# A change to a kernel

A Trainium2 kernel in raw Bass. Each change is traced through the code before it is run; then its result is given, and at the end why.

## The inputs

From the reference program:

~~~python
kernel_name = 'mk_xattn_seq_d1_seqx_r4_64a91f'
~~~

The reference program's inputs, by name, type and shape:

~~~text
x: float32 [16, 112, 320]
ctx_2048: float32 [16, 375, 512]
fside_S_0: float32 [112]
L0_xattn_W_q: float32 [320, 320]
L0_xattn_W_k: float32 [512, 320]
L0_xattn_W_v: float32 [512, 320]
L0_xattn_W_k_ip: float32 [512, 320]
L0_xattn_W_v_ip: float32 [512, 320]
L0_xattn_W_out: float32 [320, 320]
L0_xattn_b_out: float32 [320]
~~~

## The kernel

This version passes the check below. Parts that the changes do not touch are left out, as marked.

~~~python
import concourse.bass as bass
from concourse import mybir
from concourse.alu_op_type import AluOpType as ALU
from contextlib import ExitStack
F32 = mybir.dt.float32
F16 = mybir.dt.float16
ACT = mybir.ActivationFunctionType
AX = mybir.AxisListType
B, S, C = 16, 112, 320
T, E = 375, 512
NIP = 4
TX = T - NIP
H = 20
DH = C // H
P = 128
EC = E // P
CC = (C + P - 1) // P
CR = C - (CC - 1) * P
TC = T // 3
NT = 3
TROWS = [min(TC, TX - i * TC) for i in range(NT)]
NG = C // 32
HH = H // 2
VW = DH + 1 + NIP
OW = HH * 2 * VW
HALF_W = OW + HH * NIP
EPS = 1e-12
SEM_SCALE = 0.5
# ... lines 29 to 40 stand in the diff
    return P if j < CC - 1 else CR
class Batch:
    def __init__(self, n, odd, pair):
        self.n, self.odd, self.pair = n, odd, pair
    def next(self):
        return Batch(self.n + 1, 1 - self.odd, self.pair + self.odd)
    def last(self):
        return Batch(self.n - 1, 1 - self.odd, self.pair - (1 - self.odd))
def build(nc, x, ctx, mask, w_q, w_k, w_v, w_k_ip, w_v_ip, w_out, b_out, out):
    scratch = nc.dram_tensor("v_ip_scratch", (B * NIP, C), F32, kind="Internal").ap()
    stack = ExitStack()
    with stack:
        def sb(name, shape, dt=F32):
            return stack.enter_context(nc.sbuf_tensor(name, shape, dt))
        def ps(name, shape):
            return stack.enter_context(nc.psum_tensor(name, shape, F32))
# ... lines 57 to 62 stand in the diff
        mask_sb = sb("mask_sb", [S, 1])
        bias_sb = sb("bias_sb", [S, C])
        wq_sb = sb("wq_sb", [P, CC, CC * P])
        wo_sb = sb("wo_sb", [P, CC, C])
        w_raw = sb("w_raw", [P, EC, 4, C])
        w_hi = sb("w_hi", [P, EC, 2, C], F16)
        w_lo = sb("w_lo", [P, EC, 2, C], F16)
        ip_rows = sb("ip_rows", [B * NIP, E])
        ip_sq = sb("ip_sq", [B * NIP, E])
        ip_norm = sb("ip_norm", [B * NIP, 4])
        minus_half = sb("minus_half", [P, H])
        ip_diag = sb("ip_diag", [B * NIP, B * NIP])
        ip_inv = sb("ip_inv", [S, B * NIP])
        ip_T = sb("ip_T", [P, EC, B * NIP])
# ... lines 77 to 79 left out
        vip_rows = sb("vip_rows", [B * NIP, C])
        vip_diag = sb("vip_diag", [H * NIP, B, C])
# ... lines 82 to 104 stand in the diff
        vals = sb("vals", [S, H, VW])
        rsum = sb("rsum", [S, H])
        nrm = sb("nrm", [S, 4, H])
# ... lines 108 to 112 left out
        text_out = sb("text_out", [S, C])
# ... lines 114 to 116 left out
        ps_score = [ps(f"ps_score{i}", [P, 512]) for i in range(2)]
        ps_pT = ps("ps_pT", [P, 512])
        ps_gram = [ps(f"ps_gram{i}", [P, 512]) for i in range(2)]
        ps_val = ps("ps_val", [P, 512])
        ps_prep = ps("ps_prep", [P, 512])
        ps_fin = ps("ps_fin", [P, 512])
        s_w = [sem(f"s_w{i}") for i in range(4)]
# ... lines 124 to 145 stand in the diff
                eng.wait_ge(s, value)
        def all_batches(eng, body, tail):
            pairs = B // 2
            body(Batch(0, 0, 0), True, False)
            body(Batch(1, 1, 0), True, True)
            with eng.Fori(1, pairs - 1) as i:
                body(Batch(2 * i, 0, i), True, True)
                body(Batch(2 * i + 1, 1, i), True, True)
# ... lines 154 to 159 stand in the diff
                reached(sp, s_prep, NA * (a.n - 1) + PIECES_TEXT[-1] + 1)
                sp.dma_start(ctx_sb[:, :, :], ctx[a.n, :, :].rearrange("(c p) e -> p c e", p=TC)).then_inc(s_ctx, 16)
                reached(sp, s_prep, NA * (a.n - 1) + PIECE_X + 1)
                reached(sp, s_xbias, a.n)
                sp.dma_start(x_sb[:, 0:C], x[a.n, :, :]).then_inc(s_x, 16)
            def restack(dst, srcs, s):
                for quad_ in range(4):
                    ng = len(range(quad_, NG, 4))
                    for term, src in enumerate(srcs):
                        sp.dma_start(dst[32 * term:32 * term + 32, quad_::4], src[32 * quad_:32 * quad_ + 32, 0:ng]).then_inc(s, 16)
            def stack_kq(a):
                reached(sp, s_score, H * (a.n - 1))
                sp.wait_ge(s_prep_lo, NA * a.n + PIECES_K[-1] + 1)
# ... lines 173 to 204 stand in the diff
        def _(pool):
# ... lines 206 to 220 stand in the diff
            nc.gpsimd.memset(prob[:, :, TX:T], 0.0)
            for v in val:
# ... lines 223 to 229 stand in the diff
                pool.wait_ge(s_x, 16 * (a.n + 1))
                reached(pool, s_fin_ev, NF * (a.n - 1))
                nc.gpsimd.tensor_tensor(x_bias[a.odd][:, :], x_sb[:, 0:C], bias_sb[:, :], ALU.add).then_inc(s_xbias, 1)
                reached(pool, s_val, H * (a.n - 1))
                nc.gpsimd.tensor_copy(kip_st[a.odd][:, :, :], kip_all[:, :, bass.ds(a.n * NIP, NIP)]).then_inc(s_kip, 1)
# ... lines 235 to 262 stand in the diff
                n, total = 0, 3 * chunks
                for c in range(chunks):
                    for a, b_ in ((0, 0), (0, 1), (1, 0)):
                        last = nc.tensor.matmul(dst, parts_l(a, c), parts_r(b_, c), start=(n == 0), stop=(n == total - 1))
                        n += 1
# ... lines 268 to 280 stand in the diff
                    pe.wait_ge(s_x, 16 * (a.n + 1))
# ... lines 282 to 288 left out
                elif k == PIECE_Q:
                    for j in range(CC):
                        for c in range(CC):
                            last = nc.tensor.matmul(ps_prep[:, j * S:(j + 1) * S], wq_sb[0:channels(c), c, j * P:(j + 1) * P],
                                                    x_T[0:channels(c), c, :], start=(c == 0), stop=(c == CC - 1))
# ... lines 294 to 305 stand in the diff
                g = H * b.n + h
                if h == 0:
# ... lines 308 to 314 stand in the diff
                pe.wait_ge(s_prob, g + 1)
                reached(pe, s_pT_lo, g)
                for i in range(NT):
                    last = nc.tensor.transpose(ps_pT[0:TC, i * S:(i + 1) * S], prob[:, h % 4, i * TC:(i + 1) * TC],
                                               ident[0:S, 0:S])
                last.then_inc(s_pT, 1)
            def products(b, h):
                g = H * b.n + h
                if h == 0:
                    pe.wait_ge(s_prep_lo, NA * (b.n + 1))
                    pe.wait_ge(s_kip, b.n + 1)
# ... lines 326 to 346 stand in the diff
                if k == 0:
# ... lines 348 to 368 stand in the diff
                for e in range(EC):
# ... lines 370 to 392 stand in the diff
                        scores(b, h + 2)
# ... lines 394 to 404 left out
            def tail(b):
                for k in range(NF):
                    finish(b.last(), k)
# ... lines 408 to 414 stand in the diff
                    last = nc.scalar.activation(text_hi[:, :, i * TC:(i + 1) * TC],
# ... lines 416 to 418 left out
                elif k in PIECES_K:
# ... lines 420 to 423 left out
                    last = nc.scalar.activation(k_hi[0:m, j, :], ps_prep[0:m, 0:TX], ACT.Copy, scale=1.0 / W_UP)
# ... lines 425 to 443 stand in the diff
                    last = nc.scalar.activation(val[a.odd][0:m, i, :, 0:DH], ps_prep[0:m, 0:C].rearrange("p (h d) -> p h d", d=DH),
                                                ACT.Copy, scale=1.0 / W_UP)
                last.then_inc(s_prep_hi, 1)
# ... lines 447 to 460 stand in the diff
                    reached(act, s_text_out, b.n - 1)
                    reached(act, s_fin_arg, b.n - 1)
                nc.scalar.activation(half_sb[b.odd][:, half, :], ps_val[0:S, 0:HALF_W], ACT.Copy).then_inc(s_half, 1)
            def fin_exp(f):
                act.wait_ge(s_fin_arg, f.n + 1)
                reached(act, s_fprob, f.n)
                nc.scalar.activation(fexp[:, :, :], fused[:, :, :], ACT.Exp).then_inc(s_fin_exp, 1)
# ... lines 468 to 483 stand in the diff
                        probs_hi(b, h + 1)
                    elif prepare:
                        probs_hi(b.next(), 0)
                    if h + 2 < H:
# ... lines 488 to 500 stand in the diff
                store(b.last())
                act.wait_ge(s_store, 16 * B)
            all_batches(act, body, tail)
        @block.vector
# ... lines 505 to 511 stand in the diff
                    last = nc.vector.tensor_tensor(text_lo[:, :, i * TC:(i + 1) * TC],
# ... lines 513 to 521 left out
                    last = low_part(k_lo[0:m, j, :], ps_prep[0:m, 0:TX], 1.0 / W_UP, k_hi[0:m, j, :])
# ... lines 523 to 530 stand in the diff
                    if i == 0:
                        reached(dve, s_val, H * (a.n - 1))
# ... lines 533 to 541 stand in the diff
                    last = low_part(val[a.odd][0:m, i, :, VW:VW + DH], ps_prep[0:m, 0:C].rearrange("p (h d) -> p h d", d=DH),
                                    1.0 / W_UP, val[a.odd][0:m, i, :, 0:DH])
                last.then_inc(s_prep_lo, 1)
            def minimum(b, h):
                g = H * b.n + h
                dve.wait_ge(s_score, g + 1)
                reached(dve, s_prob, g - 3)
                nc.vector.tensor_reduce(low[:, h % 4:h % 4 + 1], ps_score[h % 2][0:S, 0:TX], AX.X, ALU.min).then_inc(s_low, 1)
# ... lines 550 to 561 stand in the diff
                ins.then_inc(s_chain, 1)
                dve.wait_ge(s_chain, FINAL_CHAIN * f.n + SETUP_CHAIN + k + 1)
            def soft(f, part):
                def over_ip(v):
                    return v.unsqueeze(2).to_broadcast([S, H, NIP])
                if part == 0:
                    dve.wait_ge(s_vals, f.n + 1)
                    dve.wait_ge(s_quad, H * (f.n + 1))
                    reached(dve, s_text_out, f.n)
# ... lines 571 to 579 stand in the diff
# ... lines 580 to 585 left out
                    nc.vector.tensor_tensor(fused[:, :, :], fused[:, :, :], over_ip(fmax[:, 0, :]), ALU.subtract).then_inc(s_fin_arg, 1)
                else:
# ... lines 588 to 592 left out
                    nc.vector.tensor_tensor(fprob[:, :, :], fexp[:, :, :], over_ip(fmax[:, 1, :]), ALU.mult).then_inc(s_fprob, 1)
            def finish(f, k):
                dve.wait_ge(s_fin, NF * f.n + k + 1)
                if k == 0:
                    last = nc.vector.tensor_copy(fprob_T[:, :], ps_fin[0:H * NIP, 0:S])
                elif k == 1:
                    dve.wait_ge(s_text_out, f.n + 1)
                    last = nc.vector.tensor_tensor(attn[:, 0:C], ps_fin[0:S, 0:C], text_out[:, :], ALU.add)
                elif k == 2:
                    last = nc.vector.tensor_copy(attn_T[:, :, :].rearrange("p c s -> p (c s)"), ps_fin[:, 0:CC * S])
                else:
# ... lines 604 to 624 stand in the diff
            last.then_inc(s_setup_ev, 1)
            dve.wait_ge(s_setup_ev, 2)
            for m, c0, c1 in ((P, 0, CC - 1), (CR, CC - 1, CC)):
# ... lines 628 to 664 stand in the diff
                for k in range(NF):
                    finish(b.last(), k)
# ... lines 667 to 683 left out
~~~

## The check

Each version is built for the chip and then run in the instruction-level simulator with its race detector on. The run must end, and the outputs must be finite and agree with the reference within bounds. A version can fail by a data race, a semaphore race, a deadlock, NaN or inf, wrong values, a read of memory that it has not written, or a refusal by the build. The simulator fills memory that was never written with NaN and refuses most reads of bytes that still belong to an earlier tile.

## Change 1, to the kernel above

~~~diff
--- before.py
+++ after.py
@@ -29,12 +29,19 @@
 W_UP = 64.0
 G_DOWN = 1.0 / 64.0
 Q_SCALE = DH ** -0.5
-NA = 14
-PIECES_TEXT, PIECE_X, PIECES_K, PIECE_Q, PIECES_G, PIECES_V = (0, 1, 2), 3, (4, 5, 6), 7, (8, 9, 10), (11, 12, 13)
-PREP_STEP = {0: 0, 1: 1, 2: 2, 3: 3, 4: 4, 5: 5, 6: 6, 7: 7, 9: 8, 10: 9, 12: 10, 13: 11, 15: 12, 16: 13}
+NA = 15
+PIECES_TEXT, PIECE_X, PIECES_K, PIECE_Q = (0, 1, 2), 3, (4, 5, 6), 7
+PIECES_G, PIECE_GT, PIECES_V = (8, 9, 10), 11, (12, 13, 14)
 NF = 4
-FINISH_STEP = {8: 0, 11: 1, 14: 2, 17: 3}
-SOFT_STEPS = (2, 4, 6)
+FINISH_STEP = {9: 0, 12: 1, 14: 2, 17: 3}
+PREP_STEP = {h: k for k, h in enumerate([h for h in range(19) if h not in FINISH_STEP])}
+VALS_STEP, NORM_STEP = 0, 1
+POW_STEPS = (2, 3, 4, 5)
+ARG_STEP, EXP_STEP, PROB_STEP = 6, 7, 8
+TEXT_OUT_STEP, READY_STEP = 8, 10
+POW_HEADS = H // len(POW_STEPS)
+SP_ = P
+TP = 3 * P
 FINAL_CHAIN = 11
 SETUP_CHAIN = 3
 def channels(j):
@@ -57,6 +64,7 @@
         def sem(name):
             return stack.enter_context(nc.semaphore(name))
         ident = sb("ident", [P, P])
+        ident_16 = sb("ident_16", [P, P], F16)
         ones = sb("ones", [64, S])
         head_rows = sb("head_rows", [P, 2, 4])
         q_mask = sb("q_mask", [P, 2])
@@ -82,23 +90,26 @@
         ctx_sb = sb("ctx_sb", [TC, NT, E])
         x_sb = sb("x_sb", [S, CC * P])
         x_bias = [sb(f"x_bias{i}", [S, C]) for i in range(2)]
-        text_hi = sb("text_hi", [P, EC, T], F16)
-        text_lo = sb("text_lo", [P, EC, T], F16)
+        text_hi = sb("text_hi", [P, EC, TP], F16)
+        text_lo = sb("text_lo", [P, EC, TP], F16)
         x_T = sb("x_T", [P, CC, S])
         k_hi = sb("k_hi", [P, CC, TX], F16)
         k_lo = sb("k_lo", [P, CC, TX], F16)
-        q_hi = sb("q_hi", [P, CC, 2, S], F16)
-        q_lo = sb("q_lo", [P, CC, 2, S], F16)
+        q_hi = sb("q_hi", [P, CC, 2, SP_], F16)
+        q_lo = sb("q_lo", [P, CC, 2, SP_], F16)
         k_st = [sb(f"k_st{i}", [P, NG, TX], F16) for i in range(2)]
-        q_st = [sb(f"q_st{i}", [P, NG, 2, S], F16) for i in range(2)]
+        q_st = [sb(f"q_st{i}", [P, NG, 2, SP_], F16) for i in range(2)]
         kip_st = [sb(f"kip_st{i}", [P, NG, NIP], F16) for i in range(2)]
         gram_hi = [sb(f"gram_hi{i}", [TC, NT, TX], F16) for i in range(2)]
         gram_lo = [sb(f"gram_lo{i}", [TC, NT, TX], F16) for i in range(2)]
+        gram_2hi = sb("gram_2hi", [TC, 2, TX], F16)
         val = [sb(f"val{i}", [TC, NT, H, 2 * VW], F16) for i in range(2)]
         low = sb("low", [S, 4])
         prob = sb("prob", [S, 4, T])
-        pT_hi = sb("pT_hi", [TC, 2, NT, S], F16)
-        pT_lo = sb("pT_lo", [TC, 2, NT, S], F16)
+        pT_hi = sb("pT_hi", [TC, 2, NT, SP_], F16)
+        pT_lo = sb("pT_lo", [TC, 2, NT, SP_], F16)
+        prob_16 = sb("prob_16", [S, 2, TX], F16)
+        dual = sb("dual", [S, 2, TX])
         quad_junk = sb("quad_junk", [S, 2, TX])
         quad = [sb(f"quad{i}", [S, H]) for i in range(2)]
         half_sb = [sb(f"half_sb{i}", [S, 2, HALF_W]) for i in range(2)]
@@ -124,22 +135,25 @@
         s_wq, s_wo, s_ip = sem("s_wq"), sem("s_wo"), sem("s_ip")
         s_small = sem("s_small")
         s_ctx, s_x = sem("s_ctx"), sem("s_x")
+        s_ctx0 = [sem(f"s_ctx0_{i}") for i in range(NT)]
         s_vip_out, s_vip_in = sem("s_vip_out"), sem("s_vip_in")
         s_kip_st = sem("s_kip_st")
         s_kst = [sem(f"s_kst{i}") for i in range(2)]
         s_qst = [sem(f"s_qst{i}") for i in range(2)]
         s_store = sem("s_store")
         s_zero, s_const, s_qmask, s_wsplit_hi, s_wsplit_lo = (sem(n) for n in ("s_zero", "s_const", "s_qmask", "s_wsplit_hi", "s_wsplit_lo"))
-        s_pool_set, s_dve_set = sem("s_pool_set"), sem("s_dve_set")
+        s_pool_set, s_fill, s_ipsq, s_ipdiag = sem("s_pool_set"), sem("s_fill"), sem("s_ipsq"), sem("s_ipdiag")
         s_setup_pe, s_setup_ev = sem("s_setup_pe"), sem("s_setup_ev")
         s_prep, s_prep_hi, s_prep_lo = sem("s_prep"), sem("s_prep_hi"), sem("s_prep_lo")
         s_xbias, s_kip = sem("s_xbias"), sem("s_kip")
         s_score, s_low, s_prob = sem("s_score"), sem("s_low"), sem("s_prob")
         s_pT, s_pT_hi, s_pT_lo = sem("s_pT"), sem("s_pT_hi"), sem("s_pT_lo")
+        s_prob_16, s_dual = sem("s_prob_16"), sem("s_dual")
         s_gram, s_val, s_quad, s_half = sem("s_gram"), sem("s_val"), sem("s_quad"), sem("s_half")
         s_vals, s_chain, s_n2, s_rn, s_rsum = sem("s_vals"), sem("s_chain"), sem("s_n2"), sem("s_rn"), sem("s_rsum")
         s_fin_arg, s_fin_exp, s_fprob = sem("s_fin_arg"), sem("s_fin_exp"), sem("s_fprob")
         s_text_out, s_fin, s_fin_ev = sem("s_text_out"), sem("s_fin"), sem("s_fin_ev")
+        SETUP_BANKS = (ps_prep, ps_gram[0], ps_gram[1])
         block = stack.enter_context(nc.Block())
         def reached(eng, s, value):
             if not (isinstance(value, int) and value <= 0):
@@ -154,6 +168,9 @@
             body(Batch(B - 2, 0, pairs - 1), True, True)
             body(Batch(B - 1, 1, pairs - 1), False, True)
             tail(Batch(B, 0, pairs))
+        def load_rows(eng, dst, src, s):
+            eng.dma_start(dst[:, 0:CC - 1, 0:C], src[0:(CC - 1) * P, :].rearrange("(c p) n -> p c n", p=P)).then_inc(s, 16)
+            eng.dma_start(dst[0:CR, CC - 1, 0:C], src[(CC - 1) * P:C, :]).then_inc(s, 16)
         @block.sync
         def _(sp):
             def load(a):
@@ -173,32 +190,33 @@
                 restack(k_st[a.odd], (k_hi, k_lo, k_hi, k_lo), s_kst[a.odd])
                 sp.wait_ge(s_prep_lo, NA * a.n + PIECE_Q + 1)
                 restack(q_st[a.odd], (q_hi, q_hi, q_lo, q_lo), s_qst[a.odd])
-            sp.dma_start(ctx_sb[:, :, :], ctx[0, :, :].rearrange("(c p) e -> p c e", p=TC)).then_inc(s_ctx, 16)
+            def spread_v_ip():
+                sp.wait_ge(s_setup_ev, 4)
+                sp.dma_start(scratch[:, :], vip_rows[:, :]).then_inc(s_vip_out, 16)
+                sp.wait_ge(s_vip_out, 16)
+                sp.wait_ge(s_pool_set, 1)
+                vip_view = scratch.rearrange("(b n) c -> n b c", n=NIP)
+                for h in range(H):
+                    sp.dma_start(vip_diag[h * NIP:(h + 1) * NIP, :, h * DH:(h + 1) * DH],
+                                 vip_view[:, :, h * DH:(h + 1) * DH]).then_inc(s_vip_in, 16)
+            for c in range(NT):
+                sp.dma_start(ctx_sb[:, c, :], ctx[0, c * TC:(c + 1) * TC, :]).then_inc(s_ctx0[c], 16)
             sp.wait_ge(s_zero, 1)
             sp.dma_start(x_sb[:, 0:C], x[0, :, :]).then_inc(s_x, 16)
             for b in range(B):
                 sp.dma_start(ip_rows[b * NIP:(b + 1) * NIP, :], ctx[b, TX:T, :]).then_inc(s_ip, 16)
-            for i, w in enumerate((w_k, w_v, w_k_ip, w_v_ip)):
-                sp.dma_start(w_raw[:, :, i, :], w.rearrange("(c p) n -> p c n", p=P)).then_inc(s_w[i], 16)
-            for dst, src, s in ((wq_sb, w_q, s_wq), (wo_sb, w_out, s_wo)):
-                sp.dma_start(dst[:, 0:CC - 1, 0:C], src[0:(CC - 1) * P, :].rearrange("(c p) n -> p c n", p=P)).then_inc(s, 16)
-                sp.dma_start(dst[0:CR, CC - 1, 0:C], src[(CC - 1) * P:C, :]).then_inc(s, 16)
+            sp.dma_start(bias_sb[:, :], b_out.partition_broadcast(S)).then_inc(s_small, 16)
             sp.dma_start(mask_sb[:, :], mask.rearrange("(s a) -> s a", a=1)).then_inc(s_small, 16)
-            sp.dma_start(bias_sb[:, :], b_out.partition_broadcast(S)).then_inc(s_small, 16)
+            load_rows(sp, wo_sb, w_out, s_wo)
+            sp.wait_ge(s_const, 3)
+            stack_kq(Batch(0, 0, 0))
             sp.wait_ge(s_setup_ev, 3)
             restack(kip_all, (kip_hi, kip_lo, kip_hi, kip_lo), s_kip_st)
-            sp.wait_ge(s_setup_ev, 4)
-            sp.dma_start(scratch[:, :], vip_rows[:, :]).then_inc(s_vip_out, 16)
-            sp.wait_ge(s_vip_out, 16)
-            sp.wait_ge(s_pool_set, 1)
-            vip_view = scratch.rearrange("(b n) c -> n b c", n=NIP)
-            for h in range(H):
-                sp.dma_start(vip_diag[h * NIP:(h + 1) * NIP, :, h * DH:(h + 1) * DH],
-                             vip_view[:, :, h * DH:(h + 1) * DH]).then_inc(s_vip_in, 16)
-            stack_kq(Batch(0, 0, 0))
             def body(b, prepare, finishing):
                 if prepare:
                     load(b.next())
+                    if isinstance(b.n, int) and b.n == 0:
+                        spread_v_ip()
                     stack_kq(b.next())
             all_batches(sp, body, lambda b: None)
         @block.gpsimd
@@ -206,15 +224,23 @@
             nc.gpsimd.memset(x_sb[:, C:CC * P], 0.0)
             nc.gpsimd.memset(wq_sb[:, :, C:CC * P], 0.0).then_inc(s_zero, 1)
             nc.gpsimd.memset(ident[:, :], 0.0)
-            nc.gpsimd.memset(head_rows[:, :, :], 1.0).then_inc(s_dve_set, 1)
-            pool.wait_ge(s_dve_set, 1)
+            nc.gpsimd.memset(head_rows[:, :, :], 1.0).then_inc(s_fill, 1)
+            pool.wait_ge(s_fill, 1)
             nc.gpsimd.affine_select(out=ident[:, :], in_=ident[:, :], compare_op=ALU.not_equal, fill=1.0,
                                     base=0, pattern=[[-1, P]], channel_multiplier=1).then_inc(s_const, 1)
             nc.gpsimd.affine_select(out=head_rows[:, :, :], in_=head_rows[:, :, :], compare_op=ALU.is_ge, fill=0.0,
-                                    base=0, pattern=[[-DH, 2], [-2 * DH, 4]], channel_multiplier=1).then_inc(s_dve_set, 1)
-            pool.wait_ge(s_dve_set, 2)
+                                    base=0, pattern=[[-DH, 2], [-2 * DH, 4]], channel_multiplier=1).then_inc(s_fill, 1)
+            pool.wait_ge(s_fill, 2)
             nc.gpsimd.affine_select(out=head_rows[:, :, :], in_=head_rows[:, :, :], compare_op=ALU.is_ge, fill=0.0,
                                     base=DH - 1, pattern=[[DH, 2], [2 * DH, 4]], channel_multiplier=-1).then_inc(s_const, 1)
+            for t_ in (text_hi, text_lo):
+                nc.gpsimd.memset(t_[:, :, T:TP], 0.0)
+            for t_ in (q_hi, q_lo, pT_hi, pT_lo):
+                nc.gpsimd.memset(t_[:, :, :, S:SP_], 0.0)
+            nc.gpsimd.memset(ident_16[:, :], 0.0).then_inc(s_fill, 1)
+            pool.wait_ge(s_fill, 3)
+            nc.gpsimd.affine_select(out=ident_16[:, :], in_=ident_16[:, :], compare_op=ALU.not_equal, fill=1.0,
+                                    base=0, pattern=[[-1, P]], channel_multiplier=1).then_inc(s_const, 1)
             nc.gpsimd.memset(minus_half[:, :], -0.5)
             nc.gpsimd.memset(ones[:, :], 1.0)
             nc.gpsimd.memset(attn[:, C:CC * P], 0.0)
@@ -223,7 +249,7 @@
                 nc.gpsimd.memset(v[:, :, :, DH:DH + 1], 1.0)
                 nc.gpsimd.memset(v[:, :, :, VW + DH:VW + DH + 1], 0.0)
             nc.gpsimd.memset(vip_diag[:, :, :], 0.0).then_inc(s_pool_set, 1)
-            pool.wait_ge(s_dve_set, 3)
+            pool.wait_ge(s_ipsq, 1)
             pool.wait_ge(s_pool_set, 1)
             nc.gpsimd.tensor_tensor(ip_norm[:, 2:3], ip_norm[:, 1:2], minus_half[0:B * NIP, 0:1], ALU.pow).then_inc(s_pool_set, 1)
             def ready(a):
@@ -235,28 +261,46 @@
             pool.wait_ge(s_small, 32)
             pool.wait_ge(s_kip_st, 16 * 16)
             ready(Batch(0, 0, 0))
-            def body(b, prepare, finish):
-                if finish:
-                    end(b)
-                if prepare:
-                    ready(b.next())
-            def end(b):
-                f = b.last()
-                hs = half_sb[f.odd]
-                pool.wait_ge(s_half, 2 * f.n + 2)
-                reached(pool, s_text_out, f.n)
-                reached(pool, s_fin_arg, f.n)
-                for half in range(2):
-                    o = hs[:, half, 0:OW].rearrange("s (h w) -> s h w", w=2 * VW)
-                    last = nc.gpsimd.tensor_tensor(vals[:, half * HH:(half + 1) * HH, :], o[:, :, 0:VW], o[:, :, VW:2 * VW], ALU.add)
-                last.then_inc(s_vals, 1)
-                pool.wait_ge(s_n2, f.n + 1)
-                nc.gpsimd.tensor_tensor(nrm[:, 3, :], nrm[:, 2, :], minus_half[0:S, :], ALU.pow).then_inc(s_rn, 1)
-                pool.wait_ge(s_vals, f.n + 1)
-                reached(pool, s_fin_ev, NF * f.n)
-                nc.gpsimd.tensor_tensor(text_out[:, :].rearrange("s (h d) -> s h d", d=DH), vals[:, :, 0:DH],
-                                        rsum[:, :].unsqueeze(2).to_broadcast([S, H, DH]), ALU.mult).then_inc(s_text_out, 1)
-            all_batches(pool, body, lambda b: end(b))
+            def duals(b, h):
+                g = H * b.n + h
+                pool.wait_ge(s_prob_16, g + 1)
+                reached(pool, s_quad, g - 1)
+                nc.gpsimd.tensor_tensor(dual[:, h % 2, :], prob[:, h % 4, 0:TX], prob_16[:, h % 2, :], ALU.subtract).then_inc(s_dual, 1)
+            def end(f, step):
+                if step == VALS_STEP:
+                    hs = half_sb[f.odd]
+                    pool.wait_ge(s_half, 2 * f.n + 2)
+                    reached(pool, s_text_out, f.n)
+                    reached(pool, s_fin_arg, f.n)
+                    for half in range(2):
+                        o = hs[:, half, 0:OW].rearrange("s (h w) -> s h w", w=2 * VW)
+                        last = nc.gpsimd.tensor_tensor(vals[:, half * HH:(half + 1) * HH, :], o[:, :, 0:VW], o[:, :, VW:2 * VW], ALU.add)
+                    last.then_inc(s_vals, 1)
+                if step in POW_STEPS:
+                    h0 = POW_STEPS.index(step) * POW_HEADS
+                    pool.wait_ge(s_n2, f.n + 1)
+                    nc.gpsimd.tensor_tensor(nrm[:, 3, h0:h0 + POW_HEADS], nrm[:, 2, h0:h0 + POW_HEADS],
+                                            minus_half[0:S, 0:POW_HEADS], ALU.pow).then_inc(s_rn, 1)
+                if step == TEXT_OUT_STEP:
+                    pool.wait_ge(s_vals, f.n + 1)
+                    reached(pool, s_fin_ev, NF * f.n)
+                    nc.gpsimd.tensor_tensor(text_out[:, :].rearrange("s (h d) -> s h d", d=DH), vals[:, :, 0:DH],
+                                            rsum[:, :].unsqueeze(2).to_broadcast([S, H, DH]), ALU.mult).then_inc(s_text_out, 1)
+            duals(Batch(0, 0, 0), 0)
+            def body(b, prepare, finishing):
+                for h in range(H):
+                    if h + 1 < H:
+                        duals(b, h + 1)
+                    elif prepare:
+                        duals(b.next(), 0)
+                    if finishing:
+                        end(b.last(), h)
+                    if prepare and h == READY_STEP:
+                        ready(b.next())
+            def tail(b):
+                for step in range(TEXT_OUT_STEP + 1):
+                    end(b.last(), step)
+            all_batches(pool, body, tail)
         @block.tensor
         def _(pe):
             def split3(dst, parts_l, parts_r, chunks):
@@ -268,13 +312,17 @@
                 return last
             text = (text_hi, text_lo)
             w = (w_hi, w_lo)
-            def prep(a, k):
-                reached(pe, s_prep_lo, NA * a.n + k)
-                reached(pe, s_prep_hi, NA * a.n + k)
+            def prep(a, k, banks=(ps_prep,)):
+                ps_prep = banks[k % len(banks)]
+                done = max(k + 1 - len(banks), {PIECES_K[0]: PIECES_K[0], PIECE_Q: PIECE_X + 1, PIECE_GT: PIECE_GT}.get(k, 0))
+                reached(pe, s_prep_lo, NA * a.n + done)
+                reached(pe, s_prep_hi, NA * a.n + done)
                 if k in PIECES_TEXT:
                     i = k - PIECES_TEXT[0]
-                    if i == 0:
-                        pe.wait_ge(s_ctx, 16 * (a.n + 1))
+                    if isinstance(a.n, int) and a.n == 0:
+                        pe.wait_ge(s_ctx0[i], 16)
+                    elif i == 0:
+                        pe.wait_ge(s_ctx, 16 * a.n)
                     for e in range(EC):
                         last = nc.tensor.transpose(ps_prep[:, e * TC:(e + 1) * TC], ctx_sb[:, i, e * P:(e + 1) * P], ident[0:TC, 0:TC])
                 elif k == PIECE_X:
@@ -294,12 +342,17 @@
                 elif k in PIECES_G:
                     i = k - PIECES_G[0]
                     m, n0 = TROWS[i], i * TC
-                    last = split3(ps_prep[0:m, 0:T - n0], lambda h_, e: text[h_][:, e, n0:n0 + m],
+                    last = split3(ps_prep[:, 0:T - n0], lambda h_, e: text[h_][:, e, n0:n0 + P],
                                   lambda h_, e: text[h_][:, e, n0:T], EC)
+                elif k == PIECE_GT:
+                    g, blocks = gram_hi[a.odd], ps_prep[:, :].bitcast(F16)
+                    for n, (i, j) in enumerate(((0, 1), (0, 2), (1, 2))):
+                        last = nc.tensor.transpose(blocks[0:TROWS[j], n * P:n * P + TC], g[:, i, j * TC:j * TC + TROWS[j]],
+                                                   ident_16[0:TC, 0:TC])
                 else:
                     i = k - PIECES_V[0]
                     m, n0 = TROWS[i], i * TC
-                    last = split3(ps_prep[0:m, 0:C], lambda h_, e: text[h_][:, e, n0:n0 + m],
+                    last = split3(ps_prep[:, 0:C], lambda h_, e: text[h_][:, e, n0:n0 + P],
                                   lambda h_, e: w[h_][:, e, 1, :], EC)
                 last.then_inc(s_prep, 1)
             def scores(b, h):
@@ -308,7 +361,7 @@
                     pe.wait_ge(s_kst[b.odd], 256 * (b.pair + 1))
                     pe.wait_ge(s_qst[b.odd], 256 * (b.pair + 1))
                 reached(pe, s_prob, g - 1)
-                nc.tensor.matmul(ps_score[h % 2][0:S, 0:TX], q_st[b.odd][:, h // 2, h % 2, :], k_st[b.odd][:, h // 2, :],
+                nc.tensor.matmul(ps_score[h % 2][:, 0:TX], q_st[b.odd][:, h // 2, h % 2, :], k_st[b.odd][:, h // 2, :],
                                  start=True, stop=True).then_inc(s_score, 1)
             def transposes(b, h):
                 g = H * b.n + h
@@ -326,21 +379,21 @@
                 pe.wait_ge(s_pT_lo, g + 1)
                 reached(pe, s_quad, g - 1)
                 gh, gl, v = gram_hi[b.odd], gram_lo[b.odd], val[b.odd]
-                for i in range(NT):
-                    hi, lo = pT_hi[0:TROWS[i], h % 2, i, :], pT_lo[0:TROWS[i], h % 2, i, :]
-                    for n, (p_, g_) in enumerate(((hi, gh), (hi, gl), (lo, gh))):
-                        last = nc.tensor.matmul(ps_gram[h % 2][0:S, i * TC:TX], p_, g_[0:TROWS[i], i, i * TC:TX],
-                                                start=(i == 0 and n == 0), stop=(i == NT - 1 and n == 2), skip_group_check=True)
-                last.then_inc(s_gram, 1)
                 hh = h % HH
                 if hh == 0:
                     reached(pe, s_half, 2 * b.n + h // HH)
+                o = hh * 2 * VW
                 for i in range(NT):
-                    hi, lo = pT_hi[0:TROWS[i], h % 2, i, :], pT_lo[0:TROWS[i], h % 2, i, :]
-                    o = hh * 2 * VW
-                    nc.tensor.matmul(ps_val[0:S, o:o + 2 * VW], hi, v[0:TROWS[i], i, h, :], start=(i == 0), stop=False, skip_group_check=True)
-                    nc.tensor.matmul(ps_val[0:S, o:o + VW], lo, v[0:TROWS[i], i, h, 0:VW], start=False, stop=(i == NT - 1), skip_group_check=True)
-                nc.tensor.matmul(ps_val[0:S, OW + hh * NIP:OW + (hh + 1) * NIP], q_st[b.odd][:, h // 2, h % 2, :],
+                    r, first, last = TROWS[i], i == 0, i == NT - 1
+                    hi, lo = pT_hi[0:r, h % 2, i, :], pT_lo[0:r, h % 2, i, :]
+                    nc.tensor.matmul(ps_gram[h % 2][:, 0:TX], hi, gh[0:r, i, :], start=first, stop=False, skip_group_check=True)
+                    gram = nc.tensor.matmul(ps_gram[h % 2][:, i * TC:TX], hi, gl[0:r, i, i * TC:TX], start=False, stop=last,
+                                            skip_group_check=True)
+                    nc.tensor.matmul(ps_val[:, o:o + 2 * VW], hi, v[0:r, i, h, :], start=first, stop=False, skip_group_check=True)
+                    nc.tensor.matmul(ps_val[:, o:o + VW], lo, v[0:r, i, h, 0:VW], start=False, stop=last, skip_group_check=True)
+                    if last:
+                        gram.then_inc(s_gram, 1)
+                nc.tensor.matmul(ps_val[:, OW + hh * NIP:OW + (hh + 1) * NIP], q_st[b.odd][:, h // 2, h % 2, :],
                                  kip_st[b.odd][:, h // 2, :], start=True, stop=True, skip_group_check=True).then_inc(s_val, 1)
             def finish(f, k):
                 reached(pe, s_fin_ev, NF * f.n + k)
@@ -348,21 +401,31 @@
                     pe.wait_ge(s_fprob, f.n + 1)
                     last = nc.tensor.transpose(ps_fin[0:H * NIP, 0:S], fprob[:, :, :].rearrange("s h n -> s (h n)"), ident[0:S, 0:S])
                 elif k == 1:
+                    pe.wait_ge(s_vip_in, 16 * H)
                     last = nc.tensor.matmul(ps_fin[0:S, 0:C], fprob_T[:, :], vip_diag[:, f.n, :] if isinstance(f.n, int)
                                             else vip_diag[:, bass.ds(f.n, 1), :].rearrange("p a c -> p (a c)"), start=True, stop=True)
                 elif k == 2:
                     for c in range(CC):
                         last = nc.tensor.transpose(ps_fin[:, c * S:(c + 1) * S], attn[:, c * P:(c + 1) * P], ident[0:S, 0:S])
                 else:
+                    pe.wait_ge(s_wo, 32)
                     for c in range(CC):
                         last = nc.tensor.matmul(ps_fin[0:S, 0:C], attn_T[0:channels(c), c, :], wo_sb[0:channels(c), c, :],
                                                 start=(c == 0), stop=(c == CC - 1))
                 last.then_inc(s_fin, 1)
+            start = Batch(0, 0, 0)
             pe.wait_ge(s_const, 1)
+            for k in (*PIECES_TEXT, PIECE_X):
+                prep(start, k, SETUP_BANKS)
             pe.wait_ge(s_ip, 16 * B)
             for e in range(EC):
-                last = nc.tensor.transpose(ps_prep[:, e * 64:(e + 1) * 64], ip_rows[:, e * P:(e + 1) * P], ident[0:64, 0:64])
+                last = nc.tensor.transpose(ps_val[:, e * 64:(e + 1) * 64], ip_rows[:, e * P:(e + 1) * P], ident[0:64, 0:64])
             last.then_inc(s_setup_pe, 1)
+            pe.wait_ge(s_wsplit_lo, 1)
+            for k in PIECES_K:
+                prep(start, k, SETUP_BANKS)
+            pe.wait_ge(s_wq, 32)
+            prep(start, PIECE_Q, SETUP_BANKS)
             pe.wait_ge(s_setup_ev, 1)
             pe.wait_ge(s_w[2], 16)
             for j in range(CC):
@@ -370,23 +433,24 @@
                     last = nc.tensor.matmul(ps_fin[0:channels(j), j * 64:(j + 1) * 64], w_raw[:, e, 2, j * P:j * P + channels(j)],
                                             ip_T[:, e, :], start=(e == 0), stop=(e == EC - 1))
             last.then_inc(s_setup_pe, 1)
+            pe.wait_ge(s_const, 3)
+            for k in (*PIECES_G, PIECE_GT):
+                prep(start, k, SETUP_BANKS)
             pe.wait_ge(s_w[3], 16)
             for e in range(EC):
                 last = nc.tensor.matmul(ps_val[0:64, 0:C], ip_T[:, e, :], w_raw[:, e, 3, :], start=(e == 0), stop=(e == EC - 1))
             last.then_inc(s_setup_pe, 1)
-            pe.wait_ge(s_dve_set, 4)
-            nc.tensor.matmul(ps_gram[0][0:S, 0:64], ones[:, :], ip_diag[:, :], start=True, stop=True).then_inc(s_setup_pe, 1)
-            pe.wait_ge(s_vip_in, 16 * H)
-            pe.wait_ge(s_wq, 32)
-            pe.wait_ge(s_wo, 32)
+            pe.wait_ge(s_ipdiag, 1)
+            pe.wait_ge(s_setup_ev, 3)
+            nc.tensor.matmul(ps_fin[0:S, 0:64], ones[:, :], ip_diag[:, :], start=True, stop=True).then_inc(s_setup_pe, 1)
             pe.wait_ge(s_wsplit_lo, 2)
+            for k in PIECES_V:
+                prep(start, k, SETUP_BANKS)
+            scores(start, 0)
+            scores(start, 1)
+            transposes(start, 0)
+            pe.wait_ge(s_prep_lo, NA)
             pe.wait_ge(s_setup_ev, 5)
-            for k in range(NA):
-                prep(Batch(0, 0, 0), k)
-            first = Batch(0, 0, 0)
-            scores(first, 0)
-            scores(first, 1)
-            transposes(first, 0)
             def body(b, prepare, finishing):
                 for h in range(H):
                     if h + 2 < H:
@@ -408,7 +472,8 @@
             all_batches(pe, body, tail)
         @block.scalar
         def _(act):
-            def prep_hi(a, k):
+            def prep_hi(a, k, banks=(ps_prep,)):
+                ps_prep = banks[k % len(banks)]
                 act.wait_ge(s_prep, NA * a.n + k + 1)
                 if k in PIECES_TEXT:
                     i = k - PIECES_TEXT[0]
@@ -425,19 +490,20 @@
                 elif k == PIECE_Q:
                     reached(act, s_qst[1 - a.odd], 256 * (a.last().pair + 1))
                     for e in range(2):
-                        last = nc.scalar.activation(q_hi[:, :, e, :], ps_prep[:, 0:CC * S].rearrange("p (c s) -> p c s", s=S),
+                        last = nc.scalar.activation(q_hi[:, :, e, 0:S], ps_prep[:, 0:CC * S].rearrange("p (c s) -> p c s", s=S),
                                                     ACT.Copy, scale=q_mask[:, e:e + 1])
                 elif k in PIECES_G:
                     i = k - PIECES_G[0]
                     m, n0 = TROWS[i], i * TC
                     if i == 0:
                         reached(act, s_val, H * (a.n - 1))
-                    g = gram_hi[a.odd]
-                    nc.scalar.activation(g[0:m, i, n0:n0 + m], ps_prep[0:m, 0:m], ACT.Copy, scale=G_DOWN)
+                    nc.scalar.activation(gram_hi[a.odd][0:m, i, n0:TX], ps_prep[0:m, 0:TX - n0], ACT.Copy, scale=G_DOWN)
                     if i < NT - 1:
-                        nc.scalar.activation(g[0:m, i, n0 + m:TX], ps_prep[0:m, m:TX - n0], ACT.Copy, scale=2 * G_DOWN)
+                        nc.scalar.activation(gram_2hi[0:m, i, n0 + m:TX], ps_prep[0:m, m:TX - n0], ACT.Copy, scale=2 * G_DOWN)
                     last = nc.scalar.activation(val[a.odd][0:m, i, :, DH + 1:VW],
                                                 ps_prep[0:m, TX - n0:T - n0].unsqueeze(1).to_broadcast([m, H, NIP]), ACT.Copy, scale=G_DOWN)
+                elif k == PIECE_GT:
+                    last = nc.scalar.activation(gram_hi[a.odd][:, 1, 0:TC], ps_prep[0:TC, :].bitcast(F16)[:, 0:TC], ACT.Copy)
                 else:
                     i = k - PIECES_V[0]
                     m = TROWS[i]
@@ -447,14 +513,19 @@
             def exps(b, h):
                 g = H * b.n + h
                 act.wait_ge(s_low, g + 1)
-                reached(act, s_quad, g - 3)
+                reached(act, s_dual, g - 3)
                 nc.scalar.activation(prob[:, h % 4, 0:TX], ps_score[h % 2][0:S, 0:TX], ACT.Exp, bias=low[:, h % 4:h % 4 + 1],
                                      scale=-1.0).then_inc(s_prob, 1)
             def probs_hi(b, h):
                 g = H * b.n + h
                 act.wait_ge(s_pT, g + 1)
                 reached(act, s_val, g - 1)
-                nc.scalar.activation(pT_hi[:, h % 2, :, :].rearrange("p c s -> p (c s)"), ps_pT[0:TC, 0:NT * S], ACT.Copy).then_inc(s_pT_hi, 1)
+                nc.scalar.activation(pT_hi[:, h % 2, :, 0:S], ps_pT[0:TC, 0:NT * S].rearrange("p (c s) -> p c s", s=S), ACT.Copy).then_inc(s_pT_hi, 1)
+            def halve(b, h):
+                g = H * b.n + h
+                act.wait_ge(s_prob, g + 1)
+                reached(act, s_dual, g - 1)
+                nc.scalar.activation(prob_16[:, h % 2, :], prob[:, h % 4, 0:TX], ACT.Copy, scale=0.5).then_inc(s_prob_16, 1)
             def half_out(b, half):
                 act.wait_ge(s_val, H * b.n + (half + 1) * HH)
                 if half == 0:
@@ -468,16 +539,29 @@
             def store(f):
                 act.wait_ge(s_fin_ev, NF * (f.n + 1))
                 act.dma_start(out[f.n, :, :], out_sb[:, :]).then_inc(s_store, 16)
-            for i in range(2):
+            w_drams = (w_k, w_v, w_k_ip, w_v_ip)
+            for i in (0, 2, 1, 3):
+                act.dma_start(w_raw[:, :, i, :], w_drams[i].rearrange("(c p) n -> p c n", p=P)).then_inc(s_w[i], 16)
+                if i == 0:
+                    act.wait_ge(s_zero, 1)
+                    load_rows(act, wq_sb, w_q, s_wq)
+            start = Batch(0, 0, 0)
+            def split_weight(i):
                 act.wait_ge(s_w[i], 16)
                 nc.scalar.activation(w_hi[:, :, i, :], w_raw[:, :, i, :], ACT.Copy, scale=W_UP).then_inc(s_wsplit_hi, 1)
+            for k in (*PIECES_TEXT, PIECE_X):
+                prep_hi(start, k, SETUP_BANKS)
+            split_weight(0)
             act.wait_ge(s_qmask, 1)
-            first = Batch(0, 0, 0)
-            for k in range(NA):
-                prep_hi(first, k)
-            exps(first, 0)
-            probs_hi(first, 0)
-            exps(first, 1)
+            for k in (*PIECES_K, PIECE_Q):
+                prep_hi(start, k, SETUP_BANKS)
+            split_weight(1)
+            for k in (*PIECES_G, PIECE_GT, *PIECES_V):
+                prep_hi(start, k, SETUP_BANKS)
+            exps(start, 0)
+            probs_hi(start, 0)
+            exps(start, 1)
+            halve(start, 0)
             def body(b, prepare, finishing):
                 for h in range(H):
                     if h + 1 < H:
@@ -488,13 +572,17 @@
                         exps(b, h + 2)
                     elif prepare:
                         exps(b.next(), h + 2 - H)
+                    if h + 1 < H:
+                        halve(b, h + 1)
+                    elif prepare:
+                        halve(b.next(), 0)
                     if h % HH == HH - 1:
                         half_out(b, h // HH)
                     if prepare and h in PREP_STEP:
                         prep_hi(b.next(), PREP_STEP[h])
-                    if finishing and h == SOFT_STEPS[1] + 1:
+                    if finishing and h == EXP_STEP:
                         fin_exp(b.last())
-                    if finishing and h == H - 2:
+                    if finishing and h == H - 1:
                         store(b.last())
             def tail(b):
                 fin_exp(b.last())
@@ -505,7 +593,8 @@
         def _(dve):
             def low_part(out_, psum, scale, hi):
                 return nc.vector.scalar_tensor_tensor(out=out_, in0=psum, scalar=scale, in1=hi, op0=ALU.mult, op1=ALU.subtract)
-            def prep_lo(a, k):
+            def prep_lo(a, k, banks=(ps_prep,)):
+                ps_prep = banks[k % len(banks)]
                 dve.wait_ge(s_prep_hi, NA * a.n + k + 1)
                 if k in PIECES_TEXT:
                     i = k - PIECES_TEXT[0]
@@ -523,8 +612,8 @@
                 elif k == PIECE_Q:
                     reached(dve, s_qst[1 - a.odd], 256 * (a.last().pair + 1))
                     for e in range(2):
-                        last = low_part(q_lo[:, :, e, :], ps_prep[:, 0:CC * S].rearrange("p (c s) -> p c s", s=S),
-                                        q_mask[:, e:e + 1], q_hi[:, :, e, :])
+                        last = low_part(q_lo[:, :, e, 0:S], ps_prep[:, 0:CC * S].rearrange("p (c s) -> p c s", s=S),
+                                        q_mask[:, e:e + 1], q_hi[:, :, e, 0:S])
                 elif k in PIECES_G:
                     i = k - PIECES_G[0]
                     m, n0 = TROWS[i], i * TC
@@ -533,9 +622,13 @@
                     g, gl, v = gram_hi[a.odd], gram_lo[a.odd], val[a.odd]
                     low_part(gl[0:m, i, n0:n0 + m], ps_prep[0:m, 0:m], G_DOWN, g[0:m, i, n0:n0 + m])
                     if i < NT - 1:
-                        low_part(gl[0:m, i, n0 + m:TX], ps_prep[0:m, m:TX - n0], 2 * G_DOWN, g[0:m, i, n0 + m:TX])
+                        low_part(gl[0:m, i, n0 + m:TX], ps_prep[0:m, m:TX - n0], 2 * G_DOWN, gram_2hi[0:m, i, n0 + m:TX])
                     last = low_part(v[0:m, i, :, VW + DH + 1:2 * VW],
                                     ps_prep[0:m, TX - n0:T - n0].unsqueeze(1).to_broadcast([m, H, NIP]), G_DOWN, v[0:m, i, :, DH + 1:VW])
+                elif k == PIECE_GT:
+                    r = TROWS[2]
+                    last = nc.vector.tensor_copy(gram_hi[a.odd][0:r, 2, 0:2 * TC].rearrange("p (i t) -> p i t", t=TC),
+                                                 ps_prep[0:r, :].bitcast(F16)[:, P:3 * P].rearrange("p (i t) -> p i t", t=P)[:, :, 0:TC])
                 else:
                     i = k - PIECES_V[0]
                     m = TROWS[i]
@@ -550,12 +643,13 @@
             def probs_lo(b, h):
                 g = H * b.n + h
                 dve.wait_ge(s_pT_hi, g + 1)
-                nc.vector.tensor_tensor(pT_lo[:, h % 2, :, :].rearrange("p c s -> p (c s)"), ps_pT[0:TC, 0:NT * S],
-                                        pT_hi[:, h % 2, :, :].rearrange("p c s -> p (c s)"), ALU.subtract).then_inc(s_pT_lo, 1)
+                nc.vector.tensor_tensor(pT_lo[:, h % 2, :, 0:S], ps_pT[0:TC, 0:NT * S].rearrange("p (c s) -> p c s", s=S),
+                                        pT_hi[:, h % 2, :, 0:S], ALU.subtract).then_inc(s_pT_lo, 1)
             def quadratic(b, h):
                 g = H * b.n + h
                 dve.wait_ge(s_gram, g + 1)
-                nc.vector.tensor_tensor_reduce(out=quad_junk[:, h % 2, :], in0=ps_gram[h % 2][0:S, 0:TX], in1=prob[:, h % 4, 0:TX], scale=1.0,
+                dve.wait_ge(s_dual, g + 1)
+                nc.vector.tensor_tensor_reduce(out=quad_junk[:, h % 2, :], in0=ps_gram[h % 2][0:S, 0:TX], in1=dual[:, h % 2, :], scale=1.0,
                                                scalar=0.0, op0=ALU.mult, op1=ALU.add,
                                                accum_out=quad[b.odd][:, h:h + 1]).then_inc(s_quad, 1)
             def chain(f, k, ins):
@@ -571,9 +665,9 @@
                     chain(f, 0, nc.vector.reciprocal(rsum[:, :], vals[:, :, DH]))
                     chain(f, 1, nc.vector.tensor_tensor(nrm[:, 0, :], quad[f.odd][:, :], rsum[:, :], ALU.mult))
                     chain(f, 2, nc.vector.tensor_tensor(nrm[:, 1, :], nrm[:, 0, :], rsum[:, :], ALU.mult))
-                    nc.vector.tensor_scalar(nrm[:, 2, :], nrm[:, 1, :], 1.0 / G_DOWN, EPS * EPS, ALU.mult, ALU.max).then_inc(s_n2, 1)
+                    nc.vector.tensor_scalar(nrm[:, 2, :], nrm[:, 1, :], 2.0 / G_DOWN, EPS * EPS, ALU.mult, ALU.max).then_inc(s_n2, 1)
                 elif part == 1:
-                    dve.wait_ge(s_rn, f.n + 1)
+                    dve.wait_ge(s_rn, len(POW_STEPS) * (f.n + 1))
                     reached(dve, s_fin_exp, f.n)
                     chain(f, 3, nc.vector.tensor_tensor(nrm[:, 0, :], nrm[:, 3, :], rsum[:, :], ALU.mult))
                     chain(f, 4, nc.vector.tensor_tensor(fused[:, :, :], vals[:, :, DH + 1:VW], over_ip(nrm[:, 0, :]), ALU.mult))
@@ -604,21 +698,24 @@
                     reached(dve, s_store, 16 * f.n)
                     last = nc.vector.tensor_tensor(out_sb[:, :], ps_fin[0:S, 0:C], x_bias[f.odd][:, :], ALU.add)
                 last.then_inc(s_fin_ev, 1)
+            start = Batch(0, 0, 0)
             dve.wait_ge(s_const, 2)
             nc.vector.tensor_reduce(q_mask[:, :], head_rows[:, :, :], AX.X, ALU.add).then_inc(s_chain, 1)
             dve.wait_ge(s_chain, 1)
             nc.vector.tensor_scalar(q_mask[:, :], q_mask[:, :], -Q_SCALE, None, ALU.mult).then_inc(s_qmask, 1)
+            for k in (*PIECES_TEXT, PIECE_X):
+                prep_lo(start, k, SETUP_BANKS)
+            dve.wait_ge(s_setup_pe, 1)
+            nc.vector.tensor_copy(ip_T[:, :, :].rearrange("p e t -> p (e t)"), ps_val[:, 0:EC * 64]).then_inc(s_setup_ev, 1)
+            dve.wait_ge(s_wsplit_hi, 1)
+            low_part(w_lo[:, :, 0, :], w_raw[:, :, 0, :], W_UP, w_hi[:, :, 0, :]).then_inc(s_wsplit_lo, 1)
             dve.wait_ge(s_ip, 16 * B)
             nc.vector.tensor_tensor_reduce(out=ip_sq[:, :], in0=ip_rows[:, :], in1=ip_rows[:, :], scale=1.0, scalar=0.0,
                                            op0=ALU.mult, op1=ALU.add, accum_out=ip_norm[:, 0:1]).then_inc(s_chain, 1)
             dve.wait_ge(s_chain, 2)
-            nc.vector.tensor_scalar(ip_norm[:, 1:2], ip_norm[:, 0:1], EPS * EPS, None, ALU.max).then_inc(s_dve_set, 1)
-            dve.wait_ge(s_setup_pe, 1)
-            nc.vector.tensor_copy(ip_T[:, :, :].rearrange("p e t -> p (e t)"), ps_prep[:, 0:EC * 64]).then_inc(s_setup_ev, 1)
-            dve.wait_ge(s_pool_set, 2)
-            nc.vector.tensor_scalar(ip_norm[:, 3:4], ip_norm[:, 2:3], SEM_SCALE / G_DOWN, None, ALU.mult).then_inc(s_chain, 1)
-            dve.wait_ge(s_chain, 3)
-            nc.vector.tensor_scalar(ip_diag[:, :], ident[0:64, 0:64], ip_norm[:, 3:4], None, ALU.mult).then_inc(s_dve_set, 1)
+            nc.vector.tensor_scalar(ip_norm[:, 1:2], ip_norm[:, 0:1], EPS * EPS, None, ALU.max).then_inc(s_ipsq, 1)
+            for k in (*PIECES_K, PIECE_Q):
+                prep_lo(start, k, SETUP_BANKS)
             dve.wait_ge(s_setup_pe, 2)
             for m, c0, c1 in ((P, 0, CC - 1), (CR, CC - 1, CC)):
                 last = nc.vector.tensor_copy(kip_hi[0:m, c0:c1, :].rearrange("p c t -> p (c t)"), ps_fin[0:m, c0 * 64:c1 * 64])
@@ -628,37 +725,41 @@
                 last = nc.vector.tensor_tensor(kip_lo[0:m, c0:c1, :].rearrange("p c t -> p (c t)"), ps_fin[0:m, c0 * 64:c1 * 64],
                                                kip_hi[0:m, c0:c1, :].rearrange("p c t -> p (c t)"), ALU.subtract)
             last.then_inc(s_setup_ev, 1)
+            for k in (*PIECES_G, PIECE_GT):
+                prep_lo(start, k, SETUP_BANKS)
+            dve.wait_ge(s_pool_set, 2)
+            nc.vector.tensor_scalar(ip_norm[:, 3:4], ip_norm[:, 2:3], SEM_SCALE / G_DOWN, None, ALU.mult).then_inc(s_chain, 1)
+            dve.wait_ge(s_chain, 3)
+            nc.vector.tensor_scalar(ip_diag[:, :], ident[0:64, 0:64], ip_norm[:, 3:4], None, ALU.mult).then_inc(s_ipdiag, 1)
             dve.wait_ge(s_setup_pe, 3)
             nc.vector.tensor_copy(vip_rows[:, :], ps_val[0:64, 0:C]).then_inc(s_setup_ev, 1)
+            dve.wait_ge(s_wsplit_hi, 2)
+            low_part(w_lo[:, :, 1, :], w_raw[:, :, 1, :], W_UP, w_hi[:, :, 1, :]).then_inc(s_wsplit_lo, 1)
             dve.wait_ge(s_setup_pe, 4)
-            nc.vector.tensor_copy(ip_inv[:, :], ps_gram[0][0:S, 0:64]).then_inc(s_setup_ev, 1)
-            for i in range(2):
-                dve.wait_ge(s_wsplit_hi, i + 1)
-                low_part(w_lo[:, :, i, :], w_raw[:, :, i, :], W_UP, w_hi[:, :, i, :]).then_inc(s_wsplit_lo, 1)
+            nc.vector.tensor_copy(ip_inv[:, :], ps_fin[0:S, 0:64]).then_inc(s_setup_ev, 1)
+            for k in PIECES_V:
+                prep_lo(start, k, SETUP_BANKS)
             dve.wait_ge(s_small, 32)
-            first = Batch(0, 0, 0)
-            for k in range(NA):
-                prep_lo(first, k)
-            minimum(first, 0)
-            minimum(first, 1)
-            probs_lo(first, 0)
+            minimum(start, 0)
+            minimum(start, 1)
+            probs_lo(start, 0)
             def body(b, prepare, finishing):
                 for h in range(H):
                     if h + 2 < H:
                         minimum(b, h + 2)
                     elif prepare:
                         minimum(b.next(), h + 2 - H)
+                    if prepare and h - 1 in PREP_STEP:
+                        prep_lo(b.next(), PREP_STEP[h - 1])
+                    if finishing and h - 1 in FINISH_STEP:
+                        finish(b.last(), FINISH_STEP[h - 1])
                     if h + 1 < H:
                         probs_lo(b, h + 1)
                     elif prepare:
                         probs_lo(b.next(), 0)
                     quadratic(b, h)
-                    if prepare and h in PREP_STEP:
-                        prep_lo(b.next(), PREP_STEP[h])
-                    if finishing and h in SOFT_STEPS:
-                        soft(b.last(), SOFT_STEPS.index(h))
-                    if finishing and h in FINISH_STEP:
-                        finish(b.last(), FINISH_STEP[h])
+                    if finishing and h in (NORM_STEP, ARG_STEP, PROB_STEP):
+                        soft(b.last(), (NORM_STEP, ARG_STEP, PROB_STEP).index(h))
             def tail(b):
                 for part in range(3):
                     soft(b.last(), part)
~~~

### Trace

1. Hunks in order.
- Constants: NA 14→15, PIECE_GT=11, V pieces 12–14, new FINISH_STEP/PREP_STEP, step constants for Pool (VALS 0, POW 2–5, TEXT_OUT 8, READY 10).
- Buffers: ident_16, gram_2hi, prob_16, dual; text, q and pT padded to 128 or 384.
- Semaphores: s_ctx0[3], s_fill, s_ipsq, s_ipdiag, s_prob_16, s_dual; SETUP_BANKS = ps_prep, ps_gram[0], ps_gram[1].
- SP: per-chunk ctx load, load_rows, `stack_kq(Batch(0, 0, 0))` earlier, spread_v_ip inside body 0.
- Pool: pad memsets, ident_16, duals per head, `end` cut into steps, `ready` moved into the head loop.
- PE: rotating setup banks, piece GT, 128-wide outputs, products rewritten, setup order.
- ACT: weight loads, halve, GT copy, gram_2hi, setup order, store at h=19.
- DVE: setup order, prep_lo and finish one head later, quadratic reads dual, soft at 1, 6, 8.

2. Space. Added bytes per partition: 256 + 144 + 384 + 1280 + 1484 + 384 + 1484 + 2968 = 8384. The large printed buffers (w_raw 20480, vip_diag 20480, k_st 14840, w_hi/w_lo 10240 and the rest) come to roughly 160 KiB, well under the 208 KiB usable. PSUM still has eight banks.

3. Does bank rotation in setup overwrite unread data? `done = max(k + 1 - len(banks), ...)` with three banks gives k-2, so pieces 0..k-3 are evacuated, and k-3 is the last user of the bank. Piece 4 needs all text: the dictionary gives 4. Q gives max(5, 4) = 5, which covers x_T. GT gives 11, so gram_hi from pieces 8–10 is written. Those lines close it. ps_val holds the ip transposes until s_setup_ev 1, which PE awaits before the v_ip matmul; ps_fin is reused after `pe.wait_ge(s_setup_ev, 3)`.

4. Is the fp16 transpose legal and correctly read? `blocks[0:TROWS[j], n * P:n * P + TC]` has starts 0, 128 and 256 and 125 elements. The Trainium skill's PSUM page says a 2-byte transpose writes pairs as aligned words, an odd count zeroing the half-word after the last. Slot 125 of each 128 block is never read (`[:, :, 0:TC]`, `[:, 0:TC]`). Block 0 goes to row chunk 1 columns 0:125, blocks 1 and 2 to row chunk 2 columns 0:250. The indices agree. DVE reads after `s_prep_hi`, so ACT and DVE do not share the bank at once.

5. Are padded bytes written? text T:TP, q and pT S:SP_ are memset before the increment of s_fill to 3; ident_16 then raises s_const to 3. SP waits `s_const, 3` before stack_kq, and PE before the G pieces. The widest text slice is 250:378, inside 384. The column of ones in val and the prob tail are covered through s_pool_set 2 → s_ipdiag → PE.

6. Setup cycle? DVE: pieces 0–3, ip_T, w_lo 0, ip square, K and Q, kip, G and GT, ip_diag, vip_rows, w_lo 1, ip_inv, V. PE issues its feeders in the matching order, ACT too. Pool's pow needs only s_ipsq from another engine. SP's stack_kq(0) needs pieces through Q, then the kip restack needs s_setup_ev 3. No ring found.

7. Does the prob slot get overwritten too soon, now that exps waits on s_dual? exps(g) overwrites the slot of g-4. The dual of g-4 is done through `reached(act, s_dual, g - 3)`. As for the PE transposes of g-4, ACT has already passed probs_hi(g-1), which waited `s_pT` ≥ g. That closes it. The prob_16 slot is guarded by s_dual ≥ g-1, and the dual slot by s_quad ≥ g-1.

8. Pool's `end` steps against DVE in body b with f = b.last(). h=0: duals(b,1), then vals needs s_half 2·f.n+2, raised by ACT at h=19 of the body before. h=2..5: pow needs s_n2, raised by DVE at its h=1. DVE at h=6 needs s_rn 4·(f.n+1), complete after Pool's h=5. ACT fin_exp at 7 follows, DVE at 8 follows that. No step here waits for a later one.

9. Pool's `ready(b.next())` now sits at h=10. Can its waits be met there? Its printed lines are:
`pool.wait_ge(s_x, 16 * (a.n + 1))`, `reached(pool, s_fin_ev, NF * (a.n - 1))`, then the x_bias add, then `reached(pool, s_val, H * (a.n - 1))`.
- Body 0: a.n = 1, so the s_fin_ev value is 0 and is skipped. s_x reaches 32 from load(1), whose s_xbias 1 comes from ready(0). s_val value 0 is skipped. It passes.
- Body 1: a.n = 2, so the wait is s_fin_ev ≥ 4. Only `last.then_inc(s_fin_ev, 1)` in DVE's finish raises it. Batch 0 is finished inside body 1, because `finishing` is False in body 0. The fourth increment is finish(batch 0, 3).

10. When does DVE reach that call? `if finishing and h - 1 in FINISH_STEP` with FINISH_STEP {9:0, 12:1, 14:2, 17:3} puts the four calls at h = 10, 13, 15 and 18. So Pool at h=10 waits for DVE at h=18.

11. Can DVE get from h=10 to h=18 while Pool stands still? Pool's loop calls duals(b, h+1) first, so at h=10 it has issued duals up to head 11 of batch 1: s_dual reaches 20 + 12 = 32. DVE runs quadratic(1,11) with `dve.wait_ge(s_dual, g + 1)` = 32, which passes. At h=12, quadratic(1,12) needs 33. That increment is duals(1,12), which Pool issues at h=11, behind the blocked ready(2). By then s_fin_ev is 1, from the finish at h=10. DVE is stuck at h=12, before its finish at h=13.

12. Could another engine break the ring? PE's finish does not raise s_fin_ev; its k=3 itself needs s_fin_ev 3. Nothing else raises s_dual or s_fin_ev. ACT soon stops too: halve(1,14) needs s_dual 33 and is never served. In the old body Pool ran end and ready with nothing on DVE's head path depending on Pool, so the same wait could only delay it. The ring is Pool(s_fin_ev 4) → DVE h=18 → DVE h=12 (s_dual 33) → Pool h=11.

13. Remaining places. prep_lo runs one head later on DVE, ahead of probs_lo; its feeders are ACT and PE of the earlier head. Part of PE's body order is left out, so that is not judged further. spread_v_ip in body 0 needs s_setup_ev 4, raised in setup, and its result is first awaited in body 1's finish 1.

14. Weighing. Setup and batch 0 show no race, illegal operand or unwritten read in the printed lines. In batch 1 the wait in ready(2) closes a ring with the per-head dual; it holds on every schedule, since each link is a semaphore wait in an in-order stream. The forecast is a deadlock in body 1, with Pool at h=10 and DVE at h=12.

Verdict before the run: it deadlocks (chance of passing: 3 in 100).

### Result

The version deadlocked.

~~~text
DeadlockException: Deadlock detected!
simulate(): machine quiescent with 9 timeline(s) still parked — deadlock:
  Core 0: DVE waits for PL, PL waits for DVE.
  The program has branches, so an instruction said to be still to come may never run.
  Core 0: DVE is stuck at I-7084 (CustomDveAnt, kernel.py:652): s_dual (Sem144) is 32 and must be >= 33. PL I-565 (TensorTensor, kernel.py:268) would add 1, but comes 3 instructions after I-560, where PL is stuck; 87 more instructions would add to it.
  Core 0: PL is stuck at I-560 (TensorTensor, kernel.py:258): s_fin_ev (Sem159) is 1 and must be >= 4. DVE I-7090 (TensorTensor, kernel.py:694) would add 1, but comes 5 instructions after I-7084, where DVE is stuck; 22 more instructions would add to it.
  Core 0: ACT is stuck at I-5505 (EventSemaphore, just before kernel.py:517): s_low (Sem138) is 35 and must be >= 36. DVE I-7087 (TensorReduce, kernel.py:642) would add 1, but comes 3 instructions after I-7084, where DVE is stuck; 84 more instructions would add to it.
  Core 0: SP is stuck at I-8400 (FusedRegOps, just before kernel.py:181): s_xbias (Sem135) is 2 and must be >= 3. PL I-560 (TensorTensor, kernel.py:258) would add 1, but PL is stuck at it; 3 more instructions would add to it.
  Core 0: PE is stuck at I-2321 (EventSemaphore, just before kernel.py:371): s_prob (Sem139) is 35 and must be >= 36. AC
~~~

## Trying a fix

Steps 9 to 12 found this fault: DVE I-7084 needs s_dual 33, due from Pool I-565, behind Pool I-560, which needs s_fin_ev 4 and sees 1. ACT, SP and PE merely follow, and the PE entry is cut off. The repair must put `ready` behind the duals that DVE needs for its last finish.

~~~diff
--- before.py
+++ after.py
@@ -39,5 +39,5 @@
 POW_STEPS = (2, 3, 4, 5)
 ARG_STEP, EXP_STEP, PROB_STEP = 6, 7, 8
-TEXT_OUT_STEP, READY_STEP = 8, 10
+TEXT_OUT_STEP, READY_STEP = 8, 18
 POW_HEADS = H // len(POW_STEPS)
 SP_ = P
~~~

DVE's last finish, at h=18, follows quadratic(17), whose dual Pool issues at h=16. At h=18 Pool has issued head 19's dual too, so the wait for s_fin_ev can be met. s_xbias and s_kip for the next batch are first needed in the next body, so the later place opens no new ring in the printed lines. The full count of 4 still guards x_bias. Space is unchanged; the risk is a hidden fault in later batches or in the numerics. Chance of passing: 80 in 100.

The patched version passed the check.

The run passed, which confirms that the ring is gone in the simulator; the patched version was not run on a chip. The patch cures the fault and keeps every count.

The cause says "The repair must put `ready` behind the duals". Only its s_fin_ev wait and the x_bias add have to move. The `kip_st` copy waits on s_val alone and could stay at step 10; the patch gives up that earlier place.

## Why change 1 failed

The rule comes from the code: each engine runs an in-order stream, and each of the two streams holds a wait whose increment lies behind the other's wait. A once-per-batch wait is safe only where its own engine has already issued all the per-head work that its partner needs to reach the awaited increment. A chip would hang too.

In the first passing kernel DVE's head loop awaited no per-head Pool increment, so Pool could stand at the same wait while DVE went on to its finishes.

The trace in hindsight. Steps 9 to 11 decided it, and they hold.

Two statements are false, both in step 12. The first is "nothing on DVE's head path depending on Pool" in the old body: `soft` there already waited for s_vals, s_rn and s_text_out from Pool. The true fact is that no per-head Pool increment was awaited, and those three came from `end`, which Pool called ahead of `ready`.

The second is that ACT stops because "halve(1,14) needs s_dual 33 and is never served". That call would need the count, but ACT never reaches it: the message parks ACT earlier, on s_low 36, before exps for head 15, which comes first in the same pass of the loop.

Step 13 left PE's order open, because it rests on left-out lines; the run of the patched version supports that order in the simulator.

To carry over. When per-head work is added to an engine whose loop also holds a once-per-batch wait, list at which head the awaited increments are issued, and check that the waiting engine has by then issued everything its partner needs to get there.
